# A change to a kernel

A Trainium2 kernel in Tile. Each change is traced through the code before it is run; then its result is given, and at the end why.

## The inputs

From the reference program:

~~~python
kernel_name = 'mk_conv_seq_d4_conv_nchw192_388dd7'
~~~

The reference program's inputs, by name, type and shape:

~~~text
x: float32 [4, 192, 64, 64]
L0_conv_ln_g: float32 [192]
L0_conv_ln_b: float32 [192]
L0_conv_m1_in_w: float32 [768, 192]
L0_conv_m1_conv_w: float32 [384, 4]
L0_conv_m1_conv_b: float32 [384]
L0_conv_m1_x_w: float32 [44, 384]
L0_conv_m1_dt_w: float32 [384, 12]
L0_conv_m1_dt_b: float32 [384]
L0_conv_m1_A_log: float32 [384, 16]
L0_conv_m1_D: float32 [384]
L0_conv_m1_out_w: float32 [192, 384]
L0_conv_m2_in_w: float32 [768, 192]
L0_conv_m2_conv_w: float32 [384, 4]
L0_conv_m2_conv_b: float32 [384]
L0_conv_m2_x_w: float32 [44, 384]
L0_conv_m2_dt_w: float32 [384, 12]
L0_conv_m2_dt_b: float32 [384]
L0_conv_m2_A_log: float32 [384, 16]
L0_conv_m2_D: float32 [384]
L0_conv_m2_out_w: float32 [192, 384]
L1_conv_ln1_g: float32 [192]
L1_conv_ln1_b: float32 [192]
L1_conv_in_proj_w: float32 [768, 192]
L1_conv_conv1d_w: float32 [384, 1, 3]
L1_conv_conv1d_b: float32 [384]
L1_conv_x_proj_w: float32 [44, 384]
L1_conv_dt_proj_w: float32 [384, 12]
L1_conv_dt_proj_b: float32 [384]
L1_conv_A_log: float32 [384, 16]
L1_conv_Dskip: float32 [384]
L1_conv_out_proj_w: float32 [192, 384]
L1_conv_dw_w: float32 [192, 1, 3, 3]
L1_conv_bn_g: float32 [192]
L1_conv_bn_b: float32 [192]
L1_conv_bn_mean: float32 [192]
L1_conv_bn_var: float32 [192]
L1_conv_ln2_g: float32 [192]
L1_conv_ln2_b: float32 [192]
L1_conv_mlp_w1: float32 [768, 192]
L1_conv_mlp_b1: float32 [768]
L1_conv_mlp_w2: float32 [192, 768]
L1_conv_mlp_b2: float32 [192]
L2_conv_w1: float32 [48, 192]
L2_conv_gamma: float32 [48]
L2_conv_beta: float32 [48]
L2_conv_running_mean: float32 [48]
L2_conv_running_var: float32 [48]
L2_conv_w2: float32 [1728, 48]
L2_conv_b2: float32 [1728]
L2_conv_bias: float32 [192]
L3_conv_norm1_g: float32 [192]
L3_conv_norm1_b: float32 [192]
L3_conv_w_sed: float32 [16, 192, 192]
L3_conv_proj_w: float32 [192, 192]
L3_conv_proj_b: float32 [192]
L3_conv_norm2_g: float32 [192]
L3_conv_norm2_b: float32 [192]
L3_conv_fc1_w: float32 [192, 768]
L3_conv_fc1_b: float32 [768]
L3_conv_fc2_w: float32 [768, 192]
L3_conv_fc2_b: float32 [192]
~~~

## The kernel

This version passes the check below. Parts that the changes do not touch are left out, as marked.

~~~python
# ... lines 1 to 5 stand in the diff
import concourse.tile as tile
from concourse import mybir
from concourse._compat import with_exitstack
from concourse.bass_utils import run_bass_kernel_spmd
from concourse.masks import make_identity
F32 = mybir.dt.float32
AF = mybir.ActivationFunctionType
ALU = mybir.AluOpType
AX = mybir.AxisListType
PSUM = bass.MemoryType.PSUM
DRAM = bass.MemoryType.DRAM
NB = 4
C = 192
CP = 96
HW = 64
L = HW * HW
DI = 384
ND = DI // 128
NS = 16
RK = 12
HID = 768
NH = HID // 128
T = 512
NT = L // T
NQ = 12
EPS = 1e-5
WIN = 4
# ... lines 33 to 45 stand in the diff
    def add(self, name, a):
        shape = a.shape[1:]
        n = int(np.prod(shape))
        assert a.shape[0] == self.parts
        self.at[name] = (self.width, shape)
        self.arrays.append(a.reshape(self.parts, n))
        self.width += n
    def array(self):
        return np.ascontiguousarray(np.concatenate(self.arrays, axis=1))
    def views(self, t):
        out = {}
        for name, (at, shape) in self.at.items():
            v = t[:, at : at + int(np.prod(shape))]
            if len(shape) == 2:
                v = v.rearrange("p (a b) -> p a b", a=shape[0])
            elif len(shape) == 3:
                v = v.rearrange("p (a b c) -> p a b c", a=shape[0], b=shape[1])
            out[name] = v
        return out
def chunked(a, p):
    a = a.reshape((a.shape[0] // p, p) + a.shape[1:])
    return np.moveaxis(a, 0, 1)
# ... lines 68 to 74 stand in the diff
            return x
        h = len(x) // 2
        return np.concatenate([conj(x[:h]), -x[h:]])
    def mult(a, b):
        n = len(a)
        if n == 1:
            return a * b
        h = n // 2
        a1, a2, b1, b2 = a[:h], a[h:], b[:h], b[h:]
        return np.concatenate(
            [mult(a1, b1) - mult(conj(b2), a2), mult(b2, a1) + mult(a2, conj(b1))]
# ... lines 86 to 91 stand in the diff
        self.ready = [0] * n
        self.now = 0
    def add(self, lane, gen):
        self.lanes[lane].append(gen)
    def tick(self):
        self.now += 1
        for n, lane in enumerate(self.lanes):
            if lane and self.now >= self.ready[n]:
                try:
                    self.ready[n] = self.now + next(lane[0])
                except StopIteration:
                    lane.popleft()
    def until(self, done):
        while not done():
            self.tick()
    def drain(self):
        self.until(lambda: not any(self.lanes))
class Piece:
    def __init__(self, pe=0.0, wait=0, after=(), burst=False, bank=False, lock=False):
        self.pe, self.wait, self.after, self.burst = pe, wait, after, burst
        self.bank, self.lock = bank, lock
class Behind:
    BANKS = 2
    def __init__(self, psum, tile, act, dve, lanes=4):
        self.psum, self.tile, self.act, self.dve = psum, tile, act, dve
        self.lanes = [deque() for _ in range(lanes)]
        self.says = [None] * lanes
        self.ready = [0] * lanes
        self.now, self.held, self.budget, self.pending = 0, 0, 0.0, []
        self.locked = False
    def add(self, lane, gen, said=None):
        self.lanes[lane].append((gen, said or Piece(1.7, bank=True)))
    def bank(self, shape, name):
        self.held += 1
        return self.psum.tile(shape, F32, name=name, tag="mm")
    def later(self, fn, dve=False, bank=True):
        done = [False]
        self.pending.append((self.now + (self.dve if dve else self.act), fn, done, bank))
        return done
    def issue(self, everything=False):
        keep = []
        for entry in self.pending:
# ... lines 134 to 138 left out
            else:
                keep.append(entry)
        self.pending = keep
    def try_lane(self, n, edge, force=False, idle=True):
        lane = self.lanes[n]
        if not lane:
            return None
        if self.says[n] is None:
            self.says[n] = lane[0][1]
            self.ready[n] = self.now + self.says[n].wait
# ... lines 149 to 153 left out
        if not force and (self.now < self.ready[n] or (p.burst and not edge)):
            return None
        self.locked |= p.lock
        try:
            said = next(lane[0][0])
            self.says[n] = said
            self.ready[n] = self.now + said.wait
        except StopIteration:
            lane.popleft()
            self.says[n] = None
        return p
    def tick(self, edge):
        self.now += 1
        self.issue()
        self.budget = min(self.budget + self.tile, self.tile)
        n = 0
        while n < len(self.lanes):
            p = self.try_lane(n, edge, idle=self.budget > 0)
            if p is None:
                n += 1
                continue
            self.budget -= p.pe
            if p.burst:
                edge = False
            if p.pe:
                n = 0
    def force(self, until):
        while not until():
            self.now += 1
            self.issue(True)
            if not any(self.try_lane(n, True, True) for n in range(len(self.lanes))):
                assert until() or self.pending, "stuck"
    def drain(self):
        self.force(lambda: not any(self.lanes) and not self.pending)
class NormT:
    FIRST = dict(pe=1.7, bank=True)
    def __init__(self, nc, const, work, behind):
        self.nc, self.work, self.behind = nc, work, behind
        self.mean_w = const.tile([CP, CP], F32, name="mean_w")
        nc.vector.memset(self.mean_w, 1.0 / C)
# ... lines 194 to 199 left out
    def run(self, x, g, b, d, which):
# ... lines 201 to 205 left out
        h = behind.later(
            lambda: nc.vector.tensor_tensor(
                d, x, mean.unsqueeze(1).broadcast_to([CP, 2, T]), ALU.subtract
# ... lines 209 to 211 left out
        yield Piece(after=[h], wait=3, lock=True)
        sq = self.work.tile([CP, 2, T], F32, name="ln_sq", bufs=1)
        nc.scalar.activation(sq, d, AF.Square)
        yield Piece(2.5, wait=2, bank=True)
        var = behind.bank([128, nq], "var")
        for q in range(nq):
            for k in range(2):
                nc.tensor.matmul(
                    var[:, q : q + 1],
                    sq[:, k, bass.ts(q, 128)],
# ... lines 222 to 226 left out
        rs = self.work.tile([128, nq], F32, name="ln_rs", tag=f"ln_rs{which}", bufs=1)
# ... lines 228 to 231 left out
        yield Piece(1.3, after=[h], wait=4, bank=True)
# ... lines 233 to 241 left out
        h = behind.later(
            lambda: nc.vector.tensor_tensor(
                d, d, rb.unsqueeze(1).broadcast_to([CP, 2, T]), ALU.mult
# ... lines 245 to 247 left out
        yield Piece(after=[h], wait=3)
        for k in range(2):
            nc.scalar.activation(
                d[:, k, :], d[:, k, :], AF.Identity, scale=g[:, k : k + 1], bias=b[:, k : k + 1]
            )
class MlpT:
    def __init__(self, nc, work, w1, b1, w2, behind):
        self.nc, self.work, self.w1, self.b1, self.w2 = nc, work, w1, b1, w2
        self.behind = behind
    def run(self, x, taken, last):
        nc, behind = self.nc, self.behind
        made = []
        for m in range(NH):
# ... lines 261 to 269 left out
            made.append(
# ... lines 271 to 277 left out
        yield Piece(after=made, burst=True)
        nc.scalar.activation(h, h, AF.Gelu)
        for k in range(2):
# ... lines 281 to 292 left out
            h_last = behind.later(lambda k=k, ps=ps: last(k, ps), dve=True)
        yield Piece(after=[h_last])
# ... lines 295 to 300 left out
class Mamba:
    def __init__(
        self, nc, name, taps, ins, const, work, psum_y, psum_a, dram, ident, ex, behind, shared=()
    ):
        self.behind, self.y_free, self.shared = behind, True, shared
        self.nc, self.name, self.taps, self.ex = nc, name, taps, ex
        self.work, self.psum_y, self.psum_a = work, psum_y, psum_a
        self.dram = dram
# ... lines 309 to 333 left out
    def front(self, xn, first, u):
        nc, K, behind = self.nc, self.taps, self.behind
        raw = self.work.tile([128, ND, K - 1 + T], F32, name="raw", bufs=1)
        if first:
            nc.gpsimd.memset(self.halo, 0.0)
        nc.gpsimd.tensor_copy(raw[:, :, 0 : K - 1], self.halo)
        def project(e, to):
            ps = behind.bank([128, T], "ps_in")
            for k in range(2):
                nc.tensor.matmul(
                    ps, self.in_w[:, k, bass.ts(e, 128)], xn[:, k, :], start=(k == 0), stop=(k == 1)
                )
            return behind.later(lambda: nc.scalar.copy(to, ps))
        made = []
        for d in range(ND):
            yield Piece(1.7, bank=True)
            made.append(project(d, raw[:, d, K - 1 :]))
        halves = []
        for d in range(ND):
            for j in range(K):
                if j % 2 == 0:
                    yield Piece(1.7 if j < K - 1 else 0.85, bank=j == 0, after=made + u["free"][:1])
# ... lines 356 to 362 left out
            halves.append(
# ... lines 364 to 370 left out
        yield Piece(after=halves, burst=True)
        nc.scalar.activation(xc, xc, AF.Silu)
        yield Piece(2.6, bank=True, wait=2)
        ps = behind.bank([RK + 2 * NS, T], "ps_x")
# ... lines 375 to 393 left out
        yield Piece(after=halves, burst=True)
# ... lines 395 to 402 left out
        yield Piece(1.7, bank=True, after=u["free"][1:])
        u["rows"] = rows
        z = u["z"] = self.work.tile([128, ND, T], F32, name="z", bufs=2)
        made = []
# ... lines 407 to 411 left out
        yield Piece(after=made, burst=True)
        nc.scalar.activation(z, z, AF.Silu)
        u["silu"] = True
    def load(self, u, pair, i):
        t = u["rows", pair, i] = self.work.tile([128, 4, T], F32, name=("dtE", "dtxE")[i], bufs=2)
        for j in range(4):
            row = 128 * (pair // 2) + 32 * j + 16 * (pair % 2)
# ... lines 419 to 421 left out
    def spread(self, u, o):
        B = u["B", o] = self.psum_a.tile([128, T], F32, name=f"B{o}", bufs=1)
# ... lines 424 to 430 left out
            v = self.work.tile([128, T], F32, name=f"{n}{o}", bufs=2 if n == "C" else 1)
# ... lines 432 to 436 left out
    def product(self, u, k):
        apart = k in self.shared
        if apart:
            h = self.work.tile([128, 4, T], F32, name="h_apart", bufs=2)
        else:
            h = self.work.tile([128, 4, T], F32, name="h", bufs=3)
        engine, B = (self.nc.gpsimd, "Bs") if apart else (self.nc.vector, "B")
        engine.tensor_tensor(
            h, u["rows", k // 2, 1], u[B, k % 2].unsqueeze(1).broadcast_to([128, 4, T]), ALU.mult
        )
        u["h", k] = h
# ... lines 448 to 462 left out
    def read(self, u, k):
# ... lines 464 to 471 left out
    def sum(self, u, k):
        i, h = k % 4, u.pop(("h", k))
        if i == 0:
            u["ys"] = self.psum_y.tile([128, T], F32, name="y")
        for j in range(4):
            self.nc.tensor.matmul(
                u["ys"][32 * j : 32 * j + 32, :],
                self.ex.gather[:, i // 2, :],
                h[:, j, :],
                start=(i == 0),
                stop=(i == 3 and not self.shared),
                skip_group_check=bool(self.shared),
            )
        if i == 3 and self.shared:
            c = k // 4
            self.nc.tensor.matmul(
                u["ys"],
                self.skip_w[:, c, :],
                u["xc"][:, c, :],
                start=False,
                stop=True,
                skip_group_check=True,
            )
# ... lines 495 to 508 left out
class Scans:
    AHEAD = 2
# ... lines 511 to 517 left out
    def at(self, i, fn):
        self.due.setdefault(i, []).append(fn)
    def tile(self, i):
        n, r = divmod(i, 4 * NQ)
        return self.units[n][0], self.units[n][1], r // 4, r % 4
    def run(self):
        n = len(self.units) * 4 * NQ
        m, u, _, _ = self.tile(0)
# ... lines 526 to 544 left out
    def step(self, i, n):
        m, u, k, j = self.tile(i)
        _, _, first, before, after = self.units[i // (4 * NQ)]
# ... lines 548 to 551 left out
        to = i + (12 if k % 2 else 8)
        if j == 0 and to < n:
            m2, u2, k2, _ = self.tile(to)
# ... lines 555 to 560 left out
        if j == 1 and k >= NQ - 2 and i + 8 < n:
            m2, u2, _, _ = self.tile(i + 8)
            m2.spread(u2, k - (NQ - 2))
            self.behind.budget -= 0.85
        if j == 2 and i + 6 < n:
            m2, u2, k2, _ = self.tile(i + 6)
# ... lines 567 to 569 left out
        if j == 3:
            self.behind.force(lambda: ("C", k % 2) in u)
            m.read(u, k)
            if k >= NQ - 2 and i + 8 < n:
                m2, u2, _, _ = self.tile(i + 8)
                self.behind.add(0, m2.spread_C(u2, k - (NQ - 2)), Piece(0.85, bank=True))
            if i + 1 < n:
                m2, u2, k2, _ = self.tile(i + 1)
# ... lines 578 to 597 left out
    def sum(self, m, u, k):
        m.sum(u, k)
        self.behind.budget -= 1.06
def two_mambas(tc, x, gb_ap, m_ins, ex_aps, out):
    nc = tc.nc
    nq = T // 128
    with ExitStack() as ctx:
        const = ctx.enter_context(tc.tile_pool(name="l0_const", bufs=1))
        work = ctx.enter_context(tc.tile_pool(name="l0_work", bufs=2))
        dram = ctx.enter_context(tc.tile_pool(name="l0_dram", bufs=3, space=DRAM))
        psum = ctx.enter_context(tc.tile_pool(name="l0_mm", bufs=2, space=PSUM))
        psum_y = ctx.enter_context(tc.tile_pool(name="l0_y", bufs=1, space=PSUM))
        psum_a = ctx.enter_context(tc.tile_pool(name="l0_a", bufs=1, space=PSUM))
# ... lines 611 to 628 left out
        def norm(u):
# ... lines 630 to 642 left out
            nc.gpsimd.tensor_tensor(shift, mv[:, :, 0], rs, ALU.mult)
            nc.gpsimd.tensor_scalar(shift, shift, -1.0, None, ALU.mult)
            yield Piece(wait=3)
            xs = work.tile([128, nq, C], F32, name="xs", bufs=1)
            for q in range(nq):
                nc.scalar.activation(
                    xs[:, q, :], xt[:, q, :], AF.Identity, scale=rs[:, q : q + 1], bias=shift[:, q : q + 1]
# ... lines 650 to 653 left out
            for k in range(2):
# ... lines 655 to 660 left out
                h = behind.later(
                    lambda k=k, ps=ps: nc.scalar.activation(
                        xT[:, k, :], ps, AF.Identity, scale=gb[:, k, 0:1], bias=gb[:, k, 1:2]
# ... lines 664 to 666 left out
            u["normed"][0] = True
        def front(u, i):
            yield from mambas[i].front(u["xT"], u["t"] == 0, u[i])
        def back(u):
            o = work.tile([128, nq, C], F32, name="o", bufs=2)
            made = []
            for q in range(nq):
                yield Piece(2.6, bank=True, wait=0 if q else 2)
                ps = behind.bank([128, C], "ps_out")
# ... lines 676 to 694 left out
                made.append(behind.later(lambda q=q, ps=ps: nc.scalar.copy(o[:, q, :], ps)))
            mambas[0].y_free = mambas[1].y_free = True
            yield Piece(after=made)
            u["added"][0] = True
            rows = out[u["b"], bass.ts(u["t"], T), :]
            nc.sync.dma_start(rows.rearrange("(q p) c -> p q c", p=128), o)
        units = [{"b": bi, "t": t, 0: {}, 1: {}, "added": [False], "normed": [False]} for bi in range(NB) for t in range(NT)]
        stream = []
        for n, u in enumerate(units):
            following = units[n + 1] if n + 1 < len(units) else None
            def before(i, n=n, u=u, following=following):
                if i == 0 and following:
                    load(following)
                    last = [units[n - 1]["added"]] if n else []
                    behind.add(3, norm(following), Piece(wait=3, after=last))
                if following:
                    behind.add(1, front(following, i), Piece(after=[following["normed"]]))
            for i in range(2):
                stream.append(
                    (
# ... lines 715 to 718 left out
                        (lambda u=u: behind.add(2, back(u), Piece())) if i else (lambda: None),
                    )
                )
        with tc.manual_schedule():
            load(units[0])
            behind.add(3, norm(units[0]), Piece())
            for i in range(2):
                behind.add(1, front(units[0], i), Piece(after=[units[0]["normed"]]))
            Scans(nc, stream, behind).run()
            behind.drain()
def mamba_block(tc, x, p96, p96_ap, p128, p128_ap, m_in, ex_aps, out, sums):
    nc = tc.nc
    with ExitStack() as ctx:
        const = ctx.enter_context(tc.tile_pool(name="l1_const", bufs=1))
        work = ctx.enter_context(tc.tile_pool(name="l1_work", bufs=2))
        dram = ctx.enter_context(tc.tile_pool(name="l1_dram", bufs=3, space=DRAM))
        psum = ctx.enter_context(tc.tile_pool(name="l1_mm", bufs=2, space=PSUM))
        psum_y = ctx.enter_context(tc.tile_pool(name="l1_y", bufs=1, space=PSUM))
        psum_a = ctx.enter_context(tc.tile_pool(name="l1_a", bufs=1, space=PSUM))
# ... lines 738 to 746 left out
        mamba = Mamba(
            nc, "m", 3, m_in, const, work, psum_y, psum_a, dram, ln.ident, ex, behind
# ... lines 749 to 754 left out
        nc.vector.tensor_tensor(bn_s, bn_s, w["bn_g"], ALU.mult)
        nc.vector.tensor_tensor(bn_t, bn_s, w["bn_mean"], ALU.mult)
        nc.vector.tensor_tensor(bn_t, w["bn_b"], bn_t, ALU.subtract)
# ... lines 758 to 771 left out
        def norm(u):
            xn = u["xn"] = work.tile([CP, 2, T], F32, name="xn", bufs=1)
            yield from ln.run(u["x"], w["ln1_g"], w["ln1_b"], xn, 1)
        def front(u):
            yield from mamba.front(u["xn"], u["t"] == 0, u["m"])
        def back(u):
# ... lines 778 to 780 left out
            inside = slice(1, HW + 1)
# ... lines 782 to 788 left out
            made = []
            for k in range(2):
# ... lines 791 to 800 left out
                made.append(
# ... lines 802 to 812 left out
            yield Piece(after=made)
# ... lines 814 to 818 left out
        def tail(b, t):
            s = strips[b, t]
            x2 = work.tile([CP, 2, T], F32, name="x2", bufs=2)
            made = []
            for k in range(2):
# ... lines 824 to 836 left out
                made.append(
                    behind.later(
                        lambda k=k, ps=ps: nc.scalar.activation(
# ... lines 840 to 842 left out
                            scale=bn_s[:, k : k + 1],
# ... lines 844 to 847 left out
            yield Piece(after=made, burst=True)
            nc.scalar.activation(x2, x2, AF.Gelu)
# ... lines 850 to 856 left out
            xn = work.tile([CP, 2, T], F32, name="xn2", tag="xn2", bufs=1)
            yield from ln.run(x2, w["ln2_g"], w["ln2_b"], xn, 2)
            units[b * NT + t]["past"][0] = True
            taken[0] = [False]
            behind.add(3, end(b, t, x2, xn, taken[0]), Piece(1.7, bank=True, wait=2))
        def end(b, t, x2, xn, taken):
            def last(k, ps):
# ... lines 864 to 872 left out
            yield from mlp.run(xn, taken, last)
# ... lines 874 to 883 left out
        for n, u in enumerate(units):
# ... lines 885 to 890 left out
        def after(n):
            u = units[n]
            b, t = u["b"], u["t"]
            behind.add(0, back(u), Piece(after=[units[n - 3]["past"]] if n > 2 else ()))
            first = [u["done"]] + ([units[n - 3]["ended"]] if n > 2 else [])
            for t2 in ([t - 1] if t else []) + ([t] if t == NT - 1 else []):
                behind.add(2, tail(b, t2), Piece(2.6, bank=True, after=first, wait=2))
        stream = [
            (mamba, u["m"], u["t"] == 0, lambda n=n: before(n), lambda n=n: after(n))
            for n, u in enumerate(units)
        ]
        with tc.manual_schedule():
            for u in units[:3]:
                load(u)
            behind.add(1, norm(units[0]))
            behind.add(1, front(units[0]), Piece())
            behind.add(1, norm(units[1]))
            Scans(nc, stream, behind).run()
            behind.drain()
def conv_and_windows(tc, x, sums, packs, aps, out):
    nc = tc.nc
    half, ALL = (slice(0, 64), slice(64, 128)), slice(0, 128)
    W = slice(0, NWIN)
    with ExitStack() as ctx:
        ctx.enter_context(tc.manual_schedule())
        const = ctx.enter_context(tc.tile_pool(name="l2_const", bufs=1))
# ... lines 917 to 923 stand in the diff
            return packs[name].views(t)
        w = pack("b48", nc.scalar) | pack("b96", nc.scalar) | pack("bv", nc.sync)
        def load(b, i2):
            img = work.tile([128, 3, WIN * WIN, 2, HW + 2], F32, name="img", bufs=1)
            nc.gpsimd.memset(img[:, :, :, :, 0 : HW + 2 : HW + 1], 0.0)
            if i2 == 0:
                nc.gpsimd.memset(img[:, 0:2, 0, 0, 1 : HW + 1], 0.0)
            for c, parts, ch, a in PIECES:
                rows = x[b, ch, :].rearrange("p (r i c) -> p r i c", i=WIN, c=HW)
                for v in range(2):
                    i = 2 * i2 + a - 1 + v
                    dst = img[parts, c, :, v, 1 : HW + 1]
                    if i < 0:
                        nc.sync.dma_start(dst[:, 1:, :], rows[:, :-1, WIN - 1, :])
                    else:
                        nc.sync.dma_start(dst, rows[:, :, i, :])
            return img
        def weights():
            eps = const.tile([128, 1], F32, name="eps")
            nc.vector.memset(eps, EPS)
            bn_s = const.tile([C // 4, 1], F32, name="bn_s")
            bn_t = const.tile([C // 4, 1], F32, name="bn_t")
            nc.scalar.activation(bn_s, w["var"], AF.Sqrt, bias=eps[: C // 4, :])
            nc.vector.reciprocal(bn_s, bn_s)
            nc.vector.tensor_tensor(bn_s, bn_s, w["gamma"], ALU.mult)
            nc.vector.tensor_tensor(bn_t, bn_s, w["mean"], ALU.mult)
            nc.vector.tensor_tensor(bn_t, w["beta"], bn_t, ALU.subtract)
# ... lines 951 to 955 left out
            ps = bank("ps_se")[: C // 4, 0, :NB]
# ... lines 957 to 960 left out
            se = const.tile([C // 4, NB], F32, name="se")
            nc.scalar.activation(se, ps, AF.Relu, scale=bn_s, bias=bn_t)
            wt = const.tile([128, 3, 4, NB], F32, name="wt")
            w2 = work.tile([C // 4, 4, 3, 128], F32, name="w2", tag="hid", bufs=1)
            nc.scalar.dma_start(w2, aps["se_w2"])
            ps = bank("ps_wt")[:, 0, : 3 * 4 * NB].rearrange("p (c j b) -> p c j b", c=3, j=4)
            for c in range(3):
                for j in range(4):
                    nc.tensor.matmul(
                        ps[:, c, j, :], w2[:, j, c, :], se, start=True, stop=True
                    )
            nc.vector.tensor_tensor(
                wt, ps, w["b2"].unsqueeze(3).broadcast_to([128, 3, 4, NB]), ALU.add
            )
            return eps, wt
        def bank(name):
            return psum.tile([128, 2, T], F32, name=name, tag="mm")
# ... lines 978 to 1017 stand in the diff
            nc.scalar.activation(rs, var[:, :, W], AF.Sqrt, bias=eps)
            nc.vector.reciprocal(rs, rs)
# ... lines 1020 to 1037 stand in the diff
                        at = j + tap % 3
                        src = img[:, c, :, tap // 3, at : at + HW - 3 : WIN]
                        wk = wt[:, c, tap, b : b + 1]
                        if tap == 3:
# ... lines 1042 to 1143 stand in the diff
                    for s, p, cols in sides:
                        nc.tensor.matmul(
                            ps[p], w["fc2_w"][:, m, cols], h[:, m, s, :], start=(m == 0), stop=(m == NH - 1)
                        )
                nc.vector.scalar_tensor_tensor(
                    o[:, c, :, j::WIN],
                    ps.rearrange("p (r c) -> p r c", c=HW // WIN),
                    w["fc2_b"][:, c : c + 1],
                    x3[:, c, :].rearrange("p (r c) -> p r c", c=HW // WIN),
# ... lines 1153 to 1177 stand in the diff
    dram = ctx.enter_context(tc.tile_pool(name="images", bufs=1, space=DRAM))
    x1 = dram.tile([NB, L * C], F32, name="x1")
    x2 = dram.tile([NB, C, L], F32, name="x2")
    keep = ctx.enter_context(tc.tile_pool(name="keep", bufs=1))
    sums = keep.tile([CP, 2, NB * NT], F32, name="sums")
    def m_ins(name):
        return packs[name], aps[name], aps[f"{name}_in_w"], aps[f"{name}_dt_w"]
    two_mambas(
        tc,
        aps["x"],
        aps["ln_gb"],
        [m_ins("m1"), m_ins("m2")],
        (aps["spread"], aps["gather"]),
        x1.rearrange("b (t c) -> b t c", c=C),
    )
    mamba_block(
# ... lines 1194 to 1196 left out
        aps["a96"],
        packs["a128"],
        aps["a128"],
        m_ins("m"),
        (aps["spread"], aps["gather"]),
# ... lines 1202 to 1204 left out
    conv_and_windows(tc, x2, sums, packs, aps, out)
def scan_order(a):
    a = a.reshape(ND, 4, 2, 16, 2, 8)
    return a.transpose(3, 5, 0, 2, 4, 1).reshape(128, NQ, 4)
def scan_matrices():
    spread = np.zeros((RK + 2 * NS, 4, 16, 8), np.float32)
# ... lines 1211 to 1213 left out
    gather = np.zeros((16, 8, 2, 2, 16), np.float32)
# ... lines 1215 to 1217 left out
    return spread.reshape(RK + 2 * NS, 4, 128), gather.reshape(128, 2, 32)
def laid_out(inputs):
    arrays, packs = {}, {}
    def mamba(name, in_w, conv_w, conv_b, x_w, dt_w, dt_b, A_log, D, out_w):
# ... lines 1222 to 1230 left out
        ):
            p.add(n, a if n == "A_log" else chunked(a, 128))
        arrays[f"{name}_in_w"] = chunked(in_w.T, CP)
        arrays[f"{name}_dt_w"] = dt_w.T
# ... lines 1235 to 1240 left out
    arrays["x"] = inputs["x"].reshape(NB, L, C)
    ln = np.stack([inputs["L0_conv_ln_g"], inputs["L0_conv_ln_b"]], axis=1)
    arrays["ln_gb"] = chunked(ln, CP)
    i = {k[len("L1_conv_") :]: v for k, v in inputs.items() if k.startswith("L1_conv_")}
    mamba(
        "m",
        i["in_proj_w"],
        i["conv1d_w"].reshape(DI, -1),
# ... lines 1249 to 1257 left out
    for n in ("ln1_g", "ln1_b", "bn_g", "bn_b", "bn_mean", "bn_var", "ln2_g", "ln2_b"):
        p.add(n, chunked(i[n], CP))
    p.add("dw", chunked(i["dw_w"].reshape(C, 9), CP))
    p.add("w1", chunked(i["mlp_w1"].T, CP))
    p.add("b2", chunked(i["mlp_b2"], CP))
    p = packs["a128"] = Pack(128)
    p.add("b1", chunked(i["mlp_b1"], 128))
    p.add("w2", chunked(i["mlp_w2"].T, 128))
    i = {k[len("L2_conv_") :]: v for k, v in inputs.items() if k.startswith("L2_conv_")}
    i |= {k[len("L3_conv_") :]: v for k, v in inputs.items() if k.startswith("L3_conv_")}
    p = packs["b48"] = Pack(C // 4)
    for n, k in (
        ("gamma", "gamma"),
        ("beta", "beta"),
        ("mean", "running_mean"),
        ("var", "running_var"),
    ):
        p.add(n, i[k].reshape(C // 4, 1))
    arrays["se_w2"] = paired(i["w2"].reshape(C, 9, C // 4)[:, :4]).transpose(3, 2, 1, 0)
    p = packs["b96"] = Pack(CP)
    p.add("w1", chunked(i["w1"].T, CP))
    p = packs["bv"] = Pack(128)
    p.add("b2", paired(i["b2"].reshape(C, 9)[:, :4]))
    for n in ("bias", "norm1_g", "norm1_b", "proj_b", "norm2_g", "norm2_b", "fc2_b"):
# ... lines 1282 to 1297 stand in the diff
    return {n: np.ascontiguousarray(a) for n, a in arrays.items()}, packs
def kernel(**inputs):
    inputs = {k: np.asarray(v) for k, v in inputs.items()}
    arrays, packs = laid_out(inputs)
    nc = bacc.Bacc("TRN2", target_bir_lowering=False, num_devices=1)
    aps, feeds = {}, {}
    for n, a in arrays.items():
        feeds[f"in_{n}"] = a
        aps[n] = nc.dram_tensor(
            f"in_{n}", a.shape, mybir.dt.from_np(a.dtype), kind="ExternalInput"
        ).ap()
    out = nc.dram_tensor("out_0", (NB, C, HW, HW), F32, kind="ExternalOutput").ap()
    with tile.TileContext(nc) as tc:
        program(tc, aps, packs, out)
    r = run_bass_kernel_spmd(nc, [feeds], core_ids=[0])
    return r.results[0]["out_0"]
~~~

## The check

Each version is built for the chip and then run in the instruction-level simulator with its race detector on. The run must end, and the outputs must be finite and agree with the reference within bounds. A version can fail by a data race, a semaphore race, a deadlock, NaN or inf, wrong values, a read of memory that it has not written, or a refusal by the build. The simulator fills memory that was never written with NaN and refuses most reads of bytes that still belong to an earlier tile. Tile gives a tile its slot at its first write; tiles of one tag take their slots in the order in which the code first writes them, while other ready work may be reordered; a deadlock over slots is found when the kernel is built. The race detector takes semaphore waits and drains, with what follows from them, as order. Queue order serves between TensorE's matmuls and transposes, except in the row-tile case below; on another engine it does not order a compute instruction's write after an earlier compute instruction's read, whatever the distance. It also counts as data races, when nothing orders them, two engines on one PSUM bank and 32-partition quadrant, reads included; two matmuls from different row tiles of one tiling mode into one bank and quadrant; and two Pool instructions in which different Q7 cores both read or both write the same 16 partitions, the cores being counted from each operand's start partition. A wait on an engine's compute instruction covers its earlier compute instructions. Most reads of SBUF or PSUM bytes last written under another tensor's name are refused, padding included.

## Change 1, to the kernel above

~~~diff
--- before.py
+++ after.py
@@ -1,5 +1,6 @@
-from collections import deque
+from collections import Counter, deque
 from contextlib import ExitStack
+from itertools import zip_longest
 import numpy as np
 import concourse.bacc as bacc
 import concourse.bass as bass
@@ -33,13 +34,15 @@
 NPOS = WIN * WIN
 NWIN = L // NPOS
 NP = NPOS // 2
-AHEAD = 2
+XW, X3 = 3, 3
 PIECES = (
     (0, slice(0, 128), slice(0, 128), 0),
     (1, slice(0, 64), slice(128, 192), 0),
-    (1, slice(64, 128), slice(0, 64), 1),
-    (2, slice(0, 128), slice(64, 192), 1),
+    (1, slice(64, 128), slice(128, 192), 1),
+    (2, slice(0, 128), slice(0, 128), 1),
 )
+X_SIGNS = "--+-++-+-+----++"
+W_SIGNS = "------------+-+-"
 class Pack:
     def __init__(self, parts):
         self.parts, self.arrays, self.at, self.width = parts, [], {}, 0
@@ -68,7 +71,7 @@
 def position(g, a):
     return 8 * (g // WIN) + WIN * a + g % WIN
 def paired(a):
-    return np.moveaxis(np.concatenate([a, a]).reshape((3, 128) + a.shape[1:]), 0, 1)
+    return np.stack([a[:128], np.concatenate([a[128:], a[128:]]), a[:128]], axis=1)
 def sedenion_signs():
     def conj(x):
         if len(x) == 1:
@@ -86,6 +89,15 @@
         )
     eye = np.eye(16)
     return [[int(mult(eye[i], eye[i ^ k])[k]) for k in range(16)] for i in range(16)]
+def near_convolution():
+    sign = sedenion_signs()
+    a, b = ([1 if v == "+" else -1 for v in text] for text in (X_SIGNS, W_SIGNS))
+    s, rest = [], []
+    for k in range(16):
+        row = [sign[i][k] * a[i] * b[i ^ k] for i in range(16)]
+        s.append(1 if sum(row) >= 0 else -1)
+        rest.append([i for i in range(16) if row[i] != s[k]])
+    return a, b, s, rest
 class Lanes:
     def __init__(self, n):
         self.lanes = [deque() for _ in range(n)]
@@ -917,7 +929,7 @@
         work = ctx.enter_context(tc.tile_pool(name="l2_work", bufs=2))
         dram = ctx.enter_context(tc.tile_pool(name="l2_dram", bufs=NP, space=DRAM))
         psum = ctx.enter_context(tc.tile_pool(name="l2_mm", bufs=2, space=PSUM))
-        psum_s = ctx.enter_context(tc.tile_pool(name="l2_sed", bufs=4, space=PSUM))
+        psum_s = ctx.enter_context(tc.tile_pool(name="l2_sed", bufs=2, space=PSUM))
         def pack(name, engine):
             t = const.tile([packs[name].parts, packs[name].width], F32, name=f"t_{name}")
             engine.dma_start(t, aps[name])
@@ -978,40 +990,55 @@
         first = load(0, 0)
         eps, wt = weights()
         w |= pack("bw", nc.scalar)
-        sed = []
-        for g in range(NP):
-            sed.append(const.tile([128, 3, 2 * C], F32, name=f"sed{g}"))
-            nc.scalar.dma_start(sed[g], aps["sed"][g])
+        sed = const.tile([128, 2, 16, C], F32, name="sed")
+        for i in range(2):
+            nc.scalar.dma_start(sed[:, i], aps["sed"][:, i])
         ones = const.tile([128, 1, 128], F32, name="ones")
         nc.vector.memset(ones, 1.0 / C)
-        ones = ones.broadcast_to([128, 3, 128])
-        turned = const.tile([128, 2], F32, name="turned")
-        for i, n in enumerate(("norm1_g", "norm1_b")):
-            for p, sign in zip(half, (1.0, -1.0)):
-                nc.vector.tensor_scalar_mul(turned[p, i : i + 1], w[n][p, 1:2], sign)
-        lanes = Lanes(4)
-        signs = sedenion_signs()
+        ones = ones.broadcast_to([128, 2, 128])
+        x_sign, w_sign, y_sign, rest = near_convolution()
+        flip = const.tile([128, 1], F32, name="flip")
+        twice = const.tile([128, 2], F32, name="twice")
+        for p, v in zip(half, (1.0, -1.0)):
+            nc.vector.memset(flip[p, :], v)
+            for i in range(2):
+                nc.vector.memset(twice[p, i : i + 1], v * (2.0 - 4.0 * i))
+        norm1 = {}
+        for g in range(NP):
+            key = x_sign[position(g, 0)], x_sign[position(g, 1)]
+            if key not in norm1:
+                norm1[key] = const.tile([128, 2, 3], F32, name=f"norm1_{len(norm1)}")
+                for i, n in enumerate(("norm1_g", "norm1_b")):
+                    for c, p, _, a in PIECES:
+                        nc.vector.tensor_scalar_mul(
+                            norm1[key][p, i, c : c + 1], w[n][p, c : c + 1], float(key[a])
+                        )
+        xh = const.tile([128, NP + 2, 3, NWIN], F32, name="xh")
+        at = list(range(NP))
+        spare = deque(range(NP, NP + 2))
+        w_main = const.tile([128, 16, C], F32, name="w_main")
+        w_side = const.tile([128, NP, C], F32, name="w_side")
+        lanes = Lanes(5)
         def each(outs, wt, v, cols):
             for start in (True, False):
                 for k in range(2):
                     c, p = (2 * k, ALL) if start else (1, half[k])
                     nc.tensor.matmul(
-                        outs[k], wt[p, c, cols[k]], v[p, c, :], start=start, stop=not start
+                        outs[k], wt[p, c % 2, cols[k]], v[p, c, :], start=start, stop=not start
                     )
         def full(ps):
             return [ps[:, k, W] for k in range(2)]
         def affine(o, v, g, b):
             nc.scalar.activation(o, v, AF.Identity, scale=g, bias=b)
-        def normed(v, which):
+        def normed(v, which, sq):
             mean = bank("mean")
             each(full(mean), ones, v, [ALL, ALL])
             d = work.tile([128, 3, NWIN], F32, name=f"d{which}", bufs=1)
             nc.vector.tensor_tensor(d[:, 0::2, :], v[:, 0::2, :], mean[:, :, W], ALU.subtract)
             for k, p in enumerate(half):
                 nc.vector.tensor_tensor(d[p, 1, :], v[p, 1, :], mean[p, k, W], ALU.subtract)
-            sq = work.tile([128, 3, NWIN], F32, name=f"sq{which}", bufs=1)
             nc.scalar.activation(sq, d, AF.Square)
-            yield 5
+            yield 3
             var = bank("var")
             each(full(var), ones, sq, [ALL, ALL])
             rs = work.tile([128, 2, NWIN], F32, name="rs", bufs=2)
@@ -1020,18 +1047,19 @@
             nc.gpsimd.tensor_tensor(d[:, 0::2, :], d[:, 0::2, :], rs, ALU.mult)
             for k, p in enumerate(half):
                 nc.gpsimd.tensor_tensor(d[p, 1, :], d[p, 1, :], rs[p, k, :], ALU.mult)
-            yield 12
+            yield 6
             return d
-        xw, xn, stored, outs = {}, {}, {}, {}
-        added, ready, closed = set(), set(), set()
+        xn, kept, stored, outs = {}, {}, {}, {}
+        read, ready, projected, through, closed = set(), set(), set(), set(), set()
+        turned, back = set(), set()
         def prepare(b):
             for g in range(NP):
                 i2, j = divmod(g, WIN)
                 if j == 0:
                     img = first if b == i2 == 0 else load(b, i2)
-                while b and g >= AHEAD and (b - 1, g - AHEAD) not in added:
+                while g >= XW and (b, g - XW) not in read:
                     yield 1
-                v = xw[b, g] = work.tile([128, 3, NWIN], F32, name="xw", bufs=NP + AHEAD)
+                v = work.tile([128, 3, NWIN], F32, name="xw", bufs=XW)
                 for c in range(3):
                     for tap in (3, 0, 1, 2):
                         o = v[:, c, :].rearrange("p (r c) -> p r c", c=HW // WIN)
@@ -1042,102 +1070,211 @@
                             affine(o, src, wk, w["bias"][:, c : c + 1])
                         else:
                             nc.vector.scalar_tensor_tensor(o, src, wk, o, ALU.mult, ALU.add)
-                        yield 2
-                lanes.add(3, first_norm(b, g))
-        def first_norm(b, g):
-            d = yield from normed(xw[b, g], 1)
+                        yield 1
+                kept[b, g] = dram.tile([128, 3, NWIN], F32, name="kept", bufs=2 * NP)
+                nc.sync.dma_start(kept[b, g], v)
+                lanes.add(3, first_norm(b, g, v))
+        def first_norm(b, g, v):
+            sq = work.tile([128, 3, NWIN], F32, name="sq", bufs=1)
+            d = yield from normed(v, 1, sq)
+            read.add((b, g))
             if b == 0:
-                t = xn[b, g] = work.tile([128, 4, NWIN], F32, name="xn", bufs=NP)
+                t = xn[b, g] = work.tile([128, 3, NWIN], F32, name="xn", bufs=NP)
             else:
-                t = work.tile([128, 4, NWIN], F32, name="xo", bufs=1)
+                t = sq
+            n = norm1[x_sign[position(g, 0)], x_sign[position(g, 1)]]
             for c in range(3):
-                affine(t[:, c, :], d[:, c, :], w["norm1_g"][:, c : c + 1], w["norm1_b"][:, c : c + 1])
-            affine(t[:, 3, :], d[:, 1, :], turned[:, 0:1], turned[:, 1:2])
+                affine(t[:, c, :], d[:, c, :], n[:, 0, c : c + 1], n[:, 1, c : c + 1])
             if b:
-                stored[b, g] = dram.tile([128, 4, NWIN], F32, name="ahead")
+                stored[b, g] = dram.tile([128, 3, NWIN], F32, name="ahead", bufs=NP)
                 nc.sync.dma_start(stored[b, g], t)
             ready.add((b, g))
         def fetch(b):
             for g in range(NP):
-                t = xn[b, g] = work.tile([128, 4, NWIN], F32, name="xn", bufs=NP)
+                t = xn[b, g] = work.tile([128, 3, NWIN], F32, name="xn", bufs=NP)
                 nc.sync.dma_start(t, stored.pop((b, g)))
-        def terms(k, side):
-            out, at = [], position(k, side)
-            for i in range(NP):
-                s = [signs[position(i, a)][at] for a in range(2)]
-                out += [(i, 0, 0, s[0]), (i, 1, 1 if s[0] == s[1] else 3, s[0]), (i, 2, 2, s[1])]
-            return sorted(out, key=lambda t: -t[3])
+        def butterfly(engine, s, d, a, b):
+            engine.tensor_tensor(s, a, b, ALU.add)
+            engine.tensor_tensor(d, a, b, ALU.subtract)
+        def walsh_weights():
+            for j in range(16):
+                if w_sign[j] > 0:
+                    nc.scalar.activation(sed[:, :, j, :], sed[:, :, j, :], AF.Copy, scale=-1.0)
+            def split(v, bit):
+                return v.rearrange("p (h e l) -> p e h l", e=2, l=bit * C)
+            one, two = (xh[:, 4 * i : 4 * i + 4].rearrange("p a b c -> p (a b c)") for i in range(2))
+            for i in range(2):
+                src = sed[:, i].rearrange("p j c -> p (j c)")
+                for bit, dst in ((8, one), (2, two), (1, one), (4, w_main.rearrange("p j c -> p (j c)"))):
+                    a = split(src, bit)
+                    for e, op in enumerate((ALU.add, ALU.subtract)):
+                        p, o = ALL, split(dst, bit)[:, e]
+                        if i and bit == 4:
+                            p, o = half[e], w_side[half[e]].rearrange("p (h l) c -> p h (l c)", h=2)
+                        nc.gpsimd.tensor_tensor(o, a[p, 0], a[p, 1], op)
+                        yield 1
+                    src = dst
+            turned.add("weights")
+        def both(v, to):
+            swapped = work.tile([128, NWIN], F32, name="swapped", bufs=2)
+            for k in range(2):
+                nc.scalar.copy(swapped[half[k], :], v[half[1 - k], 1, :])
+            butterfly(nc.vector, to[:, 0, :], to[:, 2, :], v[:, 0, :], v[:, 2, :])
+            nc.vector.scalar_tensor_tensor(
+                to[:, 1, :], v[:, 1, :], flip, swapped, ALU.mult, ALU.add
+            )
+        def across():
+            n = 0
+            for bit in (4, 2, 1):
+                for a in range(NP):
+                    if a & bit:
+                        continue
+                    s, d = at[a], at[a | bit]
+                    to = spare.popleft()
+                    engine = nc.gpsimd if n % 3 == 1 else nc.vector
+                    butterfly(engine, xh[:, to], xh[:, d], xh[:, s], xh[:, d])
+                    at[a] = to
+                    spare.append(s)
+                    n += 1
+                    yield 1
+        def forward(b):
+            for g in range(NP):
+                both(xn[b, g], xh[:, at[g]])
+                yield 1
+            yield from across()
+            turned.add(b)
+        def inverse(b):
+            yield from across()
+            for g in range(NP):
+                to, old = spare.popleft(), at[g]
+                both(xh[:, old], xh[:, to])
+                at[g] = to
+                spare.append(old)
+                back.add((b, g))
+                yield 1
+        def parts():
+            ps = psum_s.tile([128, 2, T], F32, name="sed_ps")
+            ends = [ps[:, k, W] for k in range(2)]
+            sides = [ps[half[k], k, NWIN:] for k in range(2)]
+            return ps, ends, sides
+        main, side = slice(0, 128), slice(128, C)
+        def spectrum(g):
+            v = xh[:, at[g]]
+            ps, ends, sides = parts()
+            for outs, cols in ((ends, main), (sides, side)):
+                for start in (True, False):
+                    for k in range(2):
+                        if start:
+                            wt, x = w_main[:, position(g, k), cols], v[:, 2 * k, :]
+                        else:
+                            wt, x = w_side[half[k], g, cols], v[half[k], 1, :]
+                        nc.tensor.matmul(outs[k], wt, x, start=start, stop=not start)
+                    lanes.tick()
+            for k in (1, 0):
+                nc.scalar.activation(v[half[k], 1, :], sides[k], AF.Copy, scale=-1.0 / 32)
+            nc.scalar.activation(v[:, 0::2, :], ps[:, :, W], AF.Copy, scale=-1.0 / 32)
+        def slots(k):
+            n = [rest[position(k, s)] for s in range(2)]
+            t = [[[(s, i, h) for i in n[s] if i // WIN % 2 == h] for h in range(2)] for s in range(2)]
+            n = [[(s, i, None) for i in n[s]] for s in range(2)]
+            def beside(*terms):
+                return [[v for v in slot if v] for slot in zip_longest(*terms)]
+            first = beside(n[0][:1]) + beside(n[1][:1])
+            first += beside(t[0][0], t[1][1]) + beside(n[0][1:] + n[1][1:]) + beside(t[0][1], t[1][0])
+            return first, beside(*n) + beside(t[0][0], t[1][1], t[0][1], t[1][0])
         def product(b, k):
             y = work.tile([128, 3, NWIN], F32, name="y", bufs=2)
-            for m, sides in enumerate(
-                (
-                    [(0, ALL, slice(0, 128))],
-                    [(0, half[0], slice(128, 192)), (1, half[1], slice(192, 256))],
-                    [(1, ALL, slice(256, 384))],
-                )
-            ):
-                ps = psum_s.tile([128, 2, NWIN], F32, name="sed_ps")
-                made = [terms(k, side) for side, _, _ in sides]
-                for n in range(3 * NP):
-                    for t, (_, parts, cols) in zip(made, sides):
-                        i, c, data, sign = t[n]
+            for cols, made in zip((main, side), slots(k)):
+                ps = psum_s.tile([128, 2, 2, NWIN], F32, name="sed_ps")
+                def group(t):
+                    return t[0], t[0] if t[2] is None else t[2]
+                left = Counter(group(t) for slot in made for t in slot)
+                begun = set()
+                for slot in made:
+                    for t in slot:
+                        s, i, h = t
+                        g, a = i // (2 * WIN) * WIN + i % WIN, i // WIN % 2
+                        p, c = (ALL, 2 * a) if h is None else (half[h], 1)
+                        bank_of = group(t)[1]
+                        out = ps[:, bank_of, s, :] if cols == main else ps[half[s], bank_of, 0, :]
+                        left[group(t)] -= 1
                         nc.tensor.matmul(
-                            ps[parts, int(sign < 0), :],
-                            sed[i ^ k][:, c, cols],
-                            xn[b, i][:, data, :],
-                            start=(n == 0 or t[n - 1][3] != sign),
-                            stop=(n == 3 * NP - 1 or t[n + 1][3] != sign),
+                            out,
+                            sed[p, int(h is not None), i ^ position(k, s), cols],
+                            xn[b, g][p, c, :],
+                            start=group(t) not in begun,
+                            stop=left[group(t)] == 0,
                         )
+                        begun.add(group(t))
                     lanes.tick()
-                neg = work.tile([128, NWIN], F32, name="neg", bufs=2)
-                nc.scalar.copy(neg, ps[:, 1, :])
-                nc.vector.tensor_tensor(y[:, m, :], ps[:, 0, :], neg, ALU.subtract)
+                assert len(begun) == 4
+                lanes.until(lambda: (b, k) in back)
+                v = xh[:, at[k]]
+                if cols == side:
+                    nc.vector.tensor_tensor(y[:, 1, :], ps[:, 1, 0, :], v[:, 1, :], ALU.add)
+                    nc.vector.tensor_tensor(y[:, 1, :], ps[:, 0, 0, :], y[:, 1, :], ALU.add)
+                else:
+                    for h in (1, 0):
+                        for s in range(2):
+                            o = y[:, 2 * s, :]
+                            nc.vector.tensor_tensor(o, ps[:, h, s, :], o if h == 0 else v[:, 2 * s, :], ALU.add)
             return y
-        def project(b, k, y):
-            yield 3
-            nc.scalar.activation(y, y, AF.Gelu)
-            yield 3
+        def signed_gelu(k, y):
+            s = [y_sign[position(k, a)] for a in range(2)]
+            if s[0] == s[1]:
+                nc.scalar.activation(y, y, AF.Gelu, scale=2.0 * s[0])
+                return
+            for a in range(2):
+                nc.scalar.activation(y[:, 2 * a, :], y[:, 2 * a, :], AF.Gelu, scale=2.0 * s[a])
+            i = int(s[0] < 0)
+            nc.scalar.activation(y[:, 1, :], y[:, 1, :], AF.Gelu, scale=twice[:, i : i + 1])
+        def project(b, k, y, x3):
+            n = b * NP + k
+            yield 2
+            signed_gelu(k, y)
+            yield 2
             ps = bank("ps_proj")
-            x3 = work.tile([128, 3, NWIN], F32, name="x3", bufs=2)
             ends = full(ps)
-            each(ends, w["proj_w"], y, [slice(0, 128), slice(64, 192)])
+            each(ends, w["proj_w"], y, [main] * 2)
             middle = [ps[p, s, NWIN:] for s, p in enumerate(half)]
-            each(middle, w["proj_w"], y, [slice(128, 192), slice(0, 64)])
-            v = xw.pop((b, k))
+            each(middle, w["proj_w"], y, [side] * 2)
             for o, c, p in (
+                (middle[1], 1, half[1]),
                 (middle[0], 1, half[0]),
-                (middle[1], 1, half[1]),
                 (ends[0], 0, ALL),
                 (ends[1], 2, ALL),
             ):
                 nc.vector.scalar_tensor_tensor(
-                    x3[p, c, :], o, w["proj_b"][p, c : c + 1], v[p, c, :], ALU.add, ALU.add
-                )
-            added.add((b, k))
-            yield 5
-            d = yield from normed(x3, 2)
+                    x3[p, c, :], o, w["proj_b"][p, c : c + 1], x3[p, c, :], ALU.add, ALU.add
+                )
+            projected.add(n)
+            yield 3
+            while n > 1 and n - 2 not in through:
+                yield 1
             xn2 = work.tile([128, 3, NWIN], F32, name="xn2", bufs=2)
+            d = yield from normed(x3, 2, xn2)
             for c in range(3):
                 affine(xn2[:, c, :], d[:, c, :], w["norm2_g"][:, c : c + 1], w["norm2_b"][:, c : c + 1])
             lanes.add(1, mlp(b, k, x3, xn2))
         def mlp(b, k, x3, xn2):
             i2, j = divmod(k, WIN)
-            yield 3
+            yield 2
             h = work.tile([128, NH, 2, NWIN], F32, name="hid", bufs=1)
             for m in range(NH):
                 ps = bank("ps_h")
                 each(full(ps), w["fc1_w"], xn2, [bass.ts(m, 128)] * 2)
                 affine(h[:, m], ps[:, :, W], 1.0, w["fc1_b"][:, m : m + 1])
-                yield 3
+                yield 2
+            through.add(b * NP + k)
             nc.scalar.activation(h, h, AF.Gelu)
-            yield 5
+            yield 3
             if j == 0:
                 outs[b, i2] = work.tile([128, 3, HW // WIN, HW], F32, name="o", bufs=1)
             o = outs[b, i2]
             for c, sides in (
-                (0, [(0, ALL, slice(0, 128))]),
-                (2, [(1, ALL, slice(64, 192))]),
-                (1, [(0, half[0], slice(128, 192)), (1, half[1], slice(0, 64))]),
+                (0, [(0, ALL, main)]),
+                (2, [(1, ALL, main)]),
+                (1, [(0, half[0], side), (1, half[1], side)]),
             ):
                 ps = bank("ps_o")[:, 0, W]
                 for m in range(NH):
@@ -1153,25 +1290,32 @@
                     ALU.add,
                     ALU.add,
                 )
-                yield 6
+                yield 2
             if j == WIN - 1:
                 for c, p, ch, a in PIECES:
                     rows = out[b, ch, :, :].rearrange("p (r i) c -> p r i c", i=WIN)
                     nc.sync.dma_start(rows[:, :, 2 * i2 + a, :], o[p, c])
-            closed.add((b, k))
+            closed.add(b * NP + k)
+        lanes.add(4, walsh_weights())
         lanes.add(2, prepare(0))
-        lanes.until(lambda: (0, NP - 1) in ready)
         for b in range(NB):
+            lanes.until(lambda: (b, NP - 1) in ready and "weights" in turned)
             if b:
-                lanes.until(lambda: (b, NP - 1) in ready)
                 fetch(b)
-                lanes.until(lambda: (b - 1, NP - 1) in added and not lanes.lanes[0])
+            lanes.add(4, forward(b))
+            lanes.until(lambda: b in turned)
             if b + 1 < NB:
                 lanes.add(2, prepare(b + 1))
+            for g in range(NP):
+                spectrum(g)
+            lanes.add(4, inverse(b))
             for k in range(NP):
-                if k > 1:
-                    lanes.until(lambda: (b, k - 2) in closed)
-                lanes.add(0, project(b, k, product(b, k)))
+                n = b * NP + k
+                lanes.until(lambda: n < 2 or n - 2 in projected)
+                lanes.until(lambda: n < X3 or n - X3 in closed)
+                x3 = work.tile([128, 3, NWIN], F32, name="x3", bufs=X3)
+                nc.sync.dma_start(x3, kept.pop((b, k)))
+                lanes.add(0, project(b, k, product(b, k), x3))
         lanes.drain()
 @with_exitstack
 def program(ctx, tc, aps, packs, out):
@@ -1282,16 +1426,10 @@
         p.add(n, paired(i[n]))
     p.add("fc1_b", chunked(i["fc1_b"], 128))
     p = packs["bw"] = Pack(128)
-    p.add("proj_w", paired(i["proj_w"]))
-    p.add("fc1_w", paired(i["fc1_w"]))
+    p.add("proj_w", paired(i["proj_w"])[:, :2])
+    p.add("fc1_w", paired(i["fc1_w"])[:, :2])
     p.add("fc2_w", chunked(i["fc2_w"], 128))
-    w_sed = i["w_sed"]
-    arrays["sed"] = np.stack(
-        [
-            chunked(np.block([[w_sed[position(g, a ^ e)] for e in range(2)] for a in range(2)]), 128)
-            for g in range(NP)
-        ]
-    )
+    arrays["sed"] = paired(np.moveaxis(i["w_sed"], 0, 1))[:, :2]
     arrays["spread"], arrays["gather"] = scan_matrices()
     for n, p in packs.items():
         arrays[n] = p.array()
~~~

### Trace

1. Hunks in order.
- Imports; `XW, X3 = 3, 3`; `PIECES` now 0:128 side 0, 128:192 side 0 and side 1 in chunk 1, 0:128 side 1; sign strings; `paired` follows that layout; `near_convolution`.
- `psum_s` goes from bufs 4 of [128,2,256] (one bank) to bufs 2 of [128,2,512] (two banks).
- Constants: `sed` [128,2,16,192], `flip`, `twice`, `norm1`, `xh` [128,10,3,256], `w_main`, `w_side`; five lanes; `each` indexes `c % 2`.
- `normed` takes `sq` from its caller; `xw` bufs 3, copied to DRAM `kept`; `xn` has 3 chunks.
- New: `walsh_weights`, `both`, `across`, `forward`, `inverse`, `spectrum`, `slots`, new `product`, `signed_gelu`.
- `project`, `mlp`: new column slices, `x3` loaded from `kept`, sets `projected`, `through`, `closed`; new main loop; host arrays.

2. PSUM space: `psum` 2 × 2 banks and `psum_s` 2 × 2 banks give 8 of 8. Both `sed_ps` shapes are 4096 bytes a partition. SBUF: the old `sed` was 8 × 4608 = 36 KiB, `xw` 30 KiB, `xn` 32 KiB, `xo` 4, in all 102. The new ones are `sed` 24, `xh` 30, `w_main` 12, `w_side` 6, `xw` 9, `xn` 24, in all 105; one more `x3` and `swapped` add 5, while `neg`, one `sq` and the thinner `proj_w`, `fc1_w` give back about 9. Growth is about nil.

3. `walsh_weights`: `one`, `two` hold 4 × 3 × 256 = 3072 = 16 × 192 elements, covering `xh` slots 0..7. Bits run 8, 2, 1, 4; for i = 1 the last step writes `w_side[half[e]]` as (h, l) with h = bit 8, so index 4h + j%4 equals g, and bit 4 equals the side a. Inputs and output share start partition 0 or 64. Spare slots 8, 9 are first written by `butterfly(... xh[:, to] ...)` before a read. `forward(0)` is traced only after `"weights" in turned`, which orders the scratch use.

4. `spectrum(g)`: `ends[k]` is bank k, columns 0:256; `sides[k]` is bank k, half k, columns 256:512. The ends group closes before the `start` of sides clears the bits. The `half[0]` matmul goes to bank 0, the `half[1]` one to bank 1, so row tiles stay in separate banks. In place on `v`: all matmuls are traced before the three activations. Scale: 1/16 for the inverse, 1/2 undone by `scale=2.0 * s`, the minus cancelling `sed` scaled by b' = -b (entries with `w_sign > 0` negated). Corrections: true − s·conv = −2s·Σrest(ax)(bW) = 2s·Σ(ax)(b'W), and conv·s = 2s·(−1/2)·conv', which is consistent.

5. `product`, group accounting. `group(t)` is (s, s) for h None and (s, h) otherwise; `bank_of` is the second entry. For main, out is `ps[:, bank_of, s, :]`: bank 0 holds groups (0,0) and (1,0), bank 1 holds (0,1) and (1,1), all on 128 partitions. The Trainium skill's page "PSUM — Partial Sum Buffer" states that a `start` matmul clears the written-bits of the whole bank over the quadrants written, so that an open group in that bank overwrites on its next matmul. Does a start fall inside another open group?

6. Order of `first`: n[0][0] starts (0,0) in bank 0; n[1][0] starts (1,1) in bank 1; then t[0][0] into (0,0) and t[1][1] into (1,1); then the remaining full terms n[0][1:], n[1][1:] into the same groups; only then t[0][1] starts (0,1) in bank 1 and t[1][0] starts (1,0) in bank 0. By then (0,0) and (1,1) have had their last term, and their data stay. This closes as long as each `rest` list is non-empty with both halves, which `assert len(begun) == 4` demands.

7. That assertion needs, for each pair k, t[0][1] and t[1][0] non-empty, and groups (0,0), (1,1) begun. Test for position 0 (k = 0, s = 0): `row[i] = sign[i][0] * a[i] * b[i]`. sign[0][0] = +1; e_i·e_i = −1 for i > 0. `W_SIGNS` is − for 0..11, then + − + −. a: 0 −, 1 −, 2 +, 3 −, 4 +, 5 +, 6 −, 7 +, 8 −, 9 +, 10 −, 11 −, 12 −, 13 −, 14 +, 15 +. row[0] = (+)(−)(−) = +. For i = 1..11, sign × b = +, so row = a: −,+,−,+,+,−,+,−,+,−,−. i = 12: (−)(−)(+) = +; 13: (−)(−)(−) = −; 14: (−)(+)(+) = −; 15: (−)(+)(−) = +. Plus: 0, 2, 4, 5, 7, 9, 12, 15, eight; the sum is 0, s = +1, rest = {1,3,6,8,10,11,13,14}. Side h = i//4 % 2: 6, 13, 14 have h = 1, so t[0][1] is filled; t[0][0] holds five. Position 4 (s = 1) and the other 14 rows are not worked out; the identity of step 4 holds for any signs.

8. Row tiles in `product`: half[0] operands go to bank 0 and half[1] operands to bank 1 in both halves, since `bank_of` = h. For side, out is `ps[half[s], bank_of, 0, :]`: groups (0,0), (1,0) share bank 0 on partitions 0:64 and 64:128, different quadrants, so interleaved starts leave each other's bits. Group (0,0) mixes full-K terms and then half terms, started by n[0][0]. Reads: `ps[:, 1, 0]` holds (0,1) and (1,1), `ps[:, 0, 0]` holds (0,0) and (1,0); all written when four groups are begun. Each `tensor_tensor` has one PSUM input. Weights: `sed[p, 1]` holds rows 128:192 on both halves through `paired`.

9. `xh` indices during `inverse`: `back.add((b, g))` follows `at[g] = to`; `product` reads `at[k]` after that. Later g take `spare.popleft()`, which holds old slots only, never a finished `at`. `forward(b+1)` is traced after product(b, 7). `both`: `swapped` copies across halves with 64 partitions from 0 or 64; the `scalar_tensor_tensor` has `v`, `flip`, `swapped` all at partition 0.

10. Slots. `xw` bufs 3: `while g >= XW and (b, g-XW) not in read`; for g < 3 of b+1, all of batch b is already `ready`. `sq` bufs 1 on lane 3, reused as `t`, released by the store DMA; its matmul readers precede the affine in trace order. `xn` bufs 8: `fetch(b)` follows all products of b−1 in trace. `kept` is a DRAM tile with bufs 16. `ahead` is a DRAM tile too; batch b+1 stores are traced after `fetch(b)`. `y` bufs 2: product n waits for n−2 in `projected`. `x3` bufs 3: waits for n−3 `closed`. `xn2` bufs 2: waits for n−2 `through`. `rs` bufs 2 is shared by lanes 0 and 3, read within the same segment. `mean`, `var`, `ps_h`, `ps_o`, `ps_proj` are consumed before each yield. Every overwrite is traced after the last reader, so no cycle appears.

11. `each` with `c % 2`: chunk 2 now holds channels 0:128, matching `paired(...)[:, 0]`; `ones` has 2 entries. In `project`, `middle[s]` starts in bank s after ends closed; output chunks and `fc2` slices match `PIECES`. `load` zeroes `img[:, 0:2, ...]` on all partitions, then the a = 1 piece (i = 0) overwrites its half, as ordered by the shared tile.

12. Weighing. No certain fault was found. The riskiest new access is the sharing of a bank by two main groups in `product`, closed by `beside(t[0][1], t[1][0])` coming last. Residual risks are the group check on shared banks, the assertion for unchecked rows, and rounding through the transform. The version is expected to pass.

Verdict before the run: it passes the check (chance of passing: 62 in 100).

### Result

The version passed the check. It also gave the right result on a Trainium2 chip.

## Why change 1 passed

A near version failed with a data race:

~~~text
PsumBankConflict: PSUM bank conflict (core 0): PE WRITE(sed_ps_46535) and the earlier PE WRITE(sed_ps_46535) both use PSUM bank 6, partitions 0-31, and nothing orders them: the earlier instruction is PE instruction #12265 and engine PE is only synchronized with PE instructions through #12239. PSUM collision: two Tensor Engine matmuls from different row tiles (stationary operands at SBUF partitions 0 and 64, tiling mode 64x64) write the same PSUM bank quadrant (partitions 0-63 and 0-63) without ordering. The PE array runs different row tiles of one tiling mode concurrently; on trn2 this is NRT error 1004 (PSUM_COLLISION) at 4 or more fp32 columns per matmul and silently wrong sums at 1-2 colu [cut]
~~~

From that version to this one (the hunks that bear on the fault; one other is left out):

~~~diff
--- before.py
+++ after.py
@@ -1176,38 +1176,47 @@
         def slots(k):
             n = [rest[position(k, s)] for s in range(2)]
-            t = [[[i for i in n[s] if i // WIN % 2 == p] for p in range(2)] for s in range(2)]
-            def beside(a, b, last):
-                for i, j in zip_longest(a, b):
-                    yield [(s, v, last) for s, v in ((0, i), (1, j)) if v is not None]
-            first, second = list(beside(t[0][0], t[1][1], True)), list(beside(t[0][1], t[1][0], True))
-            alone = [[(s, i, False)] for s in range(2) for i in n[s]]
-            alone.insert(1, alone.pop(len(n[0])))
-            together = list(beside(n[0], n[1], False))
-            return alone[:2] + first + alone[2:] + second, together[:1] + first + together[1:] + second
+            t = [[[(s, i, h) for i in n[s] if i // WIN % 2 == h] for h in range(2)] for s in range(2)]
+            n = [[(s, i, None) for i in n[s]] for s in range(2)]
+            def beside(*terms):
+                return [[v for v in slot if v] for slot in zip_longest(*terms)]
+            first = beside(n[0][:1]) + beside(n[1][:1])
+            first += beside(t[0][0], t[1][1]) + beside(n[0][1:] + n[1][1:]) + beside(t[0][1], t[1][0])
+            return first, beside(*n) + beside(t[0][0], t[1][1], t[0][1], t[1][0])
         def product(b, k):
             y = work.tile([128, 3, NWIN], F32, name="y", bufs=2)
-            ps, ends, sides = parts()
-            for outs, cols, made in zip((ends, sides), (main, side), slots(k)):
-                left = [sum(s == t[0] for slot in made for t in slot) for s in range(2)]
-                begun = [False, False]
+            for cols, made in zip((main, side), slots(k)):
+                ps = psum_s.tile([128, 2, 2, NWIN], F32, name="sed_ps")
+                def group(t):
+                    return t[0], t[0] if t[2] is None else t[2]
+                left = Counter(group(t) for slot in made for t in slot)
+                begun = set()
                 for slot in made:
-                    for s, i, last in slot:
+                    for t in slot:
+                        s, i, h = t
                         g, a = i // (2 * WIN) * WIN + i % WIN, i // WIN % 2
-                        p, c = (half[a], 1) if last else (ALL, 2 * a)
-                        left[s] -= 1
+                        p, c = (ALL, 2 * a) if h is None else (half[h], 1)
+                        bank_of = group(t)[1]
+                        out = ps[:, bank_of, s, :] if cols == main else ps[half[s], bank_of, 0, :]
+                        left[group(t)] -= 1
                         nc.tensor.matmul(
-                            outs[s],
-                            sed[p, int(last), i ^ position(k, s), cols],
+                            out,
+                            sed[p, int(h is not None), i ^ position(k, s), cols],
                             xn[b, g][p, c, :],
-                            start=not begun[s],
-                            stop=left[s] == 0,
+                            start=group(t) not in begun,
+                            stop=left[group(t)] == 0,
                         )
-                        begun[s] = True
+                        begun.add(group(t))
                     lanes.tick()
-            lanes.until(lambda: (b, k) in back)
-            v = xh[:, at[k]]
-            for s in (1, 0):
-                nc.vector.tensor_tensor(y[half[s], 1, :], sides[s], v[half[s], 1, :], ALU.add)
-            nc.vector.tensor_tensor(y[:, 0::2, :], ps[:, :, W], v[:, 0::2, :], ALU.add)
+                assert len(begun) == 4
+                lanes.until(lambda: (b, k) in back)
+                v = xh[:, at[k]]
+                if cols == side:
+                    nc.vector.tensor_tensor(y[:, 1, :], ps[:, 1, 0, :], v[:, 1, :], ALU.add)
+                    nc.vector.tensor_tensor(y[:, 1, :], ps[:, 0, 0, :], y[:, 1, :], ALU.add)
+                else:
+                    for h in (1, 0):
+                        for s in range(2):
+                            o = y[:, 2 * s, :]
+                            nc.vector.tensor_tensor(o, ps[:, h, s, :], o if h == 0 else v[:, 2 * s, :], ALU.add)
             return y
         def signed_gelu(k, y):
~~~

The weakest place is the 64-row matmuls in `product`. Their operands `sed[p, ...]` and `xn[b, g][p, c, :]` start at partition 0 or 64, so they run on different row tiles. The check and the message state the rule: queue order does not order matmuls of different row tiles of one tiling mode in one bank and quadrant. The Trainium skill's page "PSUM — Partial Sum Buffer" reports the same collision on trn2.

The near version chose the bank by output position. Every term went to `outs[s]`, with `p, c = (half[a], 1) if last`, so bank s took both row tiles. The message names `sed_ps`, operands at partitions 0 and 64, mode 64x64, partitions 0-63. That fits `sides[0]`, whose 64-row terms are those of `t[0][0]` at partition 0 and those of `t[0][1]` at partition 64.

This version chooses the bank by row tile. `group(t)` has `t[2]` as its second entry for a half term and `bank_of = group(t)[1]`, so 64-row operands at partition 0 write bank 0 only and those at partition 64 bank 1 only. VectorE then adds the two banks.

The price is two `main` groups per bank on the same partitions. `beside(t[0][1], t[1][0])` comes last in `first`, so their `start` clears the written-bits only after groups (0,0) and (1,1) have ended. No run with an earlier placement is shown.

The trace in hindsight. Step 8 decided it: "`bank_of` = h" is what the near version lacked. Step 12 ranked the written-bits order of step 6 as riskiest; the near run failed on row tiles instead.

Step 6 is false in "non-empty with both halves, which `assert len(begun) == 4` demands". The assertion needs only `t[0][1]` and `t[1][0]` non-empty; full terms begin (0,0) and (1,1), as step 7 says. The counts of steps 2 and 7 recompute.

Step 2 compared growth without a total, since some tiles are left out. Step 7 worked one row of 16. The pass settles the space, the assertion for all pairs, the group check on shared banks, and rounding.

To carry over. When a change splits a contraction into 64-row matmuls with operands at partitions 0 and 64, list the PSUM bank and quadrants each writes, and check that no bank and quadrant takes both row tiles unordered. Where two accumulation groups then share a bank and quadrant, check that the second `start` follows the first group's last matmul.
